# A change to a kernel

A Trainium2 kernel in raw Bass. Each change is traced through the code before it is run; then its result is given, and at the end why.

## The inputs

The reference program's inputs, by name, type and shape:

~~~text
x: float32 [4, 1024, 256]
ctx_768: float32 [4, 77, 192]
L0_xattn_Wq: float32 [256, 512]
L0_xattn_Wk: float32 [192, 512]
L0_xattn_Wv: float32 [192, 512]
L0_xattn_Wo: float32 [512, 256]
L0_xattn_bo: float32 [256]
L0_ffn_gate_w: float32 [256, 8]
L0_ffn_w1: float32 [8, 256, 1024]
L0_ffn_b1: float32 [8, 1024]
L0_ffn_w2: float32 [8, 1024, 256]
L0_ffn_b2: float32 [8, 256]
L1_xattn_Wq: float32 [256, 1024]
L1_xattn_Wk: float32 [192, 1024]
L1_xattn_Wv: float32 [192, 1024]
L1_xattn_Wo: float32 [1024, 256]
L1_xattn_bo: float32 [256]
L1_ffn_Wg: float32 [256, 16]
L1_ffn_bg: float32 [16]
L1_ffn_w1: float32 [16, 256, 256]
L1_ffn_b1: float32 [16, 1]
L1_ffn_w2: float32 [16, 256, 256]
L1_ffn_b2: float32 [16, 1]
L1_ffn_w3: float32 [16, 256, 256]
L1_ffn_b3: float32 [16, 1]
~~~

## The kernel

This version passes the check below. Parts that the changes do not touch are left out, as marked.

~~~python
from contextlib import ExitStack
import concourse.bass as bass
from concourse import mybir
F32 = mybir.dt.float32
F32R = mybir.dt.float32r
U32 = mybir.dt.uint32
ALU = mybir.AluOpType
ACT = mybir.ActivationFunctionType
AX_X = mybir.AxisListType.X
P = 128
B, S, D = 4, 1024, 256
KD = D // P
# ... lines 13 to 15 left out
DH = 64
# ... lines 17 to 24 left out
FT = F0 // P
CHK = 512
NCK = S // CHK
TPC = CHK // P
E1, K1 = 16, 64
# ... lines 30 to 33 left out
class Program:
    def __init__(self, nc, ctx):
        self.nc, self.ctx = nc, ctx
        self.banks = ctx.enter_context(nc.psum_tensor("banks", [P, 8, 512], F32))
        self.bank = [self.banks[:, i, :] for i in range(8)]
# ... lines 39 to 46 left out
        self.stage = self.sb("stage", [P, STAGE])
# ... lines 48 to 50 left out
        self.wg = self.sb("choice_wg", [P, KD, 3 * E1])
        self.bg = self.sb("choice_bg", [P, 1])
        self.first_row = self.sb("choice_first_row", [P, 1])
        self.bias = self.sb("choice_bias", [P, 3, E1])
# ... lines 55 to 61 left out
    def wait_apart(self, engine, sem, value):
        engine.wait_ge(sem, value)
        spare = self.carry[:, self.carries:self.carries + 1]
        if engine is self.nc.vector:
            ins = engine.memset(spare, 0.0)
        else:
            ins = engine.tensor_tensor(spare, self.one[:], self.one[:], ALU.mult)
        self.carries += 1
        return ins
    def load_choice_constants(self, sp, wg_in, bg_in, first_row_in, b1_in, b2_in, b3_in):
# ... lines 72 to 74 left out
        for n, bi in enumerate((b1_in, b2_in, b3_in)):
            sp.dma_start(self.bias[:, n, :], bi.to_broadcast([P, E1])).then_inc(self.bias_in, 16)
    def query_weights(self, layer):
        pairs = HEADS[layer] // 2
        return (self.stage[:, 0:pairs * D].rearrange("p (c n) -> p c n", c=pairs),
                self.stage[:, STAGE // 2:STAGE // 2 + pairs * D].rearrange("p (c n) -> p c n", c=pairs))
    def sb(self, name, shape, dt=F32):
        return self.ctx.enter_context(self.nc.sbuf_tensor(name, shape, dt))
    def sem(self, name):
        return self.ctx.enter_context(self.nc.semaphore(name))
def attention_phase(pr, name, heads, kT, vT, bo_in, load=None, choice_constants=None):
# ... lines 86 to 105 left out
    with ExitStack() as ctx:
        def sb(nm, shape, dt=F32):
            return ctx.enter_context(nc.sbuf_tensor(f"{name}.{nm}", shape, dt))
        def sem(nm):
            return pr.sem(f"{name}_{nm}")
        def reach(engine, semaphore, count):
            if count > 0:
                engine.wait_ge(semaphore, count)
# ... lines 114 to 198 left out
        def by_parity(banks):
            lo, hi = banks
            return pr.banks[:, lo:hi + 1, 0:HALF].rearrange("p o (r j) -> p o r j", j=NC)
# ... lines 202 to 225 left out
        def setup_hi(act, banks, q, j):
            if j < KD:
                return act.activation(g_by_parity(g_hi, q, j), by_parity(banks), ACT.Copy)
            c = V_USES[j - KD]
            return act.activation(v_hi[:, q % 2, c[0]:c[-1] + 1, :].rearrange("p c d -> p (c d)"),
                                  pr.bank[banks[0]][:, 0:len(c) * D], ACT.Copy)
        def setup_lo(dve, banks, q, j):
            if j < KD:
                return dve.tensor_tensor(g_by_parity(g_lo, q, j), by_parity(banks), g_by_parity(g_hi, q, j).bitcast(F32),
                                         ALU.subtract)
            c = V_USES[j - KD]
            part = (slice(None), q % 2, slice(c[0], c[-1] + 1), slice(None))
            return dve.tensor_tensor(v_lo[part].rearrange("p c d -> p (c d)"), pr.bank[banks[0]][:, 0:len(c) * D],
                                     v_hi[part].bitcast(F32).rearrange("p c d -> p (c d)"), ALU.subtract)
        def place_v(act, q, odd):
            b, g = q // groups, q % groups
            lo = DH * odd
            act.activation(vtail[lo:lo + DH, :, odd * TAILS // 2:odd * TAILS // 2 + NC - DH],
                           vT[lo:lo + DH, g * GP:(g + 1) * GP, b * NC + DH:(b + 1) * NC],
                           ACT.Copy).then_inc(vtail_ready, 1)
# ... lines 246 to 263 left out
        def take_rstd(pool, b):
            cols = bass.ts(b, NT)
            pool.wait_ge(bare_ve_done, b + 1 - BARE)
            pool.tensor_tensor(pr.rstd[:, cols], bare_ve[:, b, :], power[:], ALU.pow).then_inc(bare_rstd_done, 1)
            pool.wait_ge(bare_rstd_done, b + 1 - BARE)
            pool.tensor_tensor(pr.shift[:, cols], minus_mean[:, cols], pr.rstd[:, cols], ALU.mult).then_inc(shift_done, 1)
        def normalise(act, u):
            b, _, _, t = place(u)
# ... lines 272 to 274 left out
            act.activation(xn[:, u % 2, :], pr.x[:, i, :], ACT.Identity, scale=pr.rstd[:, i:i + 1],
                           bias=pr.shift[:, i:i + 1]).then_inc(xn_ready, 1)
        with nc.Block() as block:
            @block.sync
            def _(sp):
                if load:
# ... lines 281 to 285 left out
                    for dst, src, done in ((cT[:], halves(ctxT_in), proj_in), (wk, halves(wk_in[0]), proj_in),
# ... lines 287 to 292 left out
                        sp.dma_start(dst, src).then_inc(done, 16)
# ... lines 294 to 300 left out
            def _(pe):
                def project(dst, w, j):
                    for c in range(2):
                        mm = pe.matmul(dst[:, 0:B * NC], w[:, c, bass.ts(j, P)], cT[:, c, :], start=(c == 0), stop=(c == 1))
# ... lines 305 to 320 left out
                for j in range(SETUP):
# ... lines 322 to 325 left out
                    reach(pe, misc_free, FIRST_USES[j][3])
# ... lines 327 to 329 left out
            def _(act):
                def project_copy(n, m, bank):
                    act.wait_ge(proj_done, m + 1 + (OWN if n else 0))
                    kv, j = divmod(m, HEADS[n] // 2)
                    dst = (pr.vT if kv else pr.kT)[n][:, j, :]
                    act.activation(dst, bank[:, 0:B * NC], ACT.Copy, scale=1.0 if kv else DH ** -0.5).then_inc(proj_copied, 1)
# ... lines 336 to 355 left out
            def _(dve):
# ... lines 357 to 370 left out
            def _(pool):
# ... lines 372 to 380 left out
        def _(pe):
# ... lines 382 to 385 left out
            def misc(n, use, banks, before):
# ... lines 387 to 390 left out
                reach(pe, misc_free, before)
# ... lines 392 to 396 left out
            def scores(u):
                _, _, p, t = place(u)
                reach(pe, sub_done, u - 1)
                reach(pe, tail_copied, u - 2)
# ... lines 401 to 409 left out
            def probs_transpose(u):
                pe.wait_ge(mul_done, u + 1)
                pe.wait_ge(sub_done, min(u + 2, UNITS))
                reach(pe, pT_copied, u)
# ... lines 414 to 418 left out
            def attend(u):
                p = place(u)[2]
                pe.wait_ge(pT_lo_done, u + 1)
                reach(pe, res_done, u)
# ... lines 423 to 443 left out
        def _(act):
            def misc(n, use, banks, before):
                act.wait_ge(misc_written, n + 1)
                if use[0] == "prep":
                    t = use[1] % NT
                    ins = act.activation(xT_hi[:, :, bass.ts(t, P)],
                                         pr.bank[banks[0]][:, 0:D].rearrange("p (c t) -> p c t", c=KD), ACT.Copy)
# ... lines 451 to 456 left out
            def probT_copy(u):
                act.wait_ge(tr_done, u + 1)
                reach(act, av_done, u - 1)
                for dst in (pT_hi, pT):
                    ins = act.activation(dst[:, u % 2, FULL * P:PW], tail_bank(u), ACT.Copy)
                ins.then_inc(tail_copied, 1)
                for dst in (pT_hi, pT):
                    ins = act.activation(dst[:, u % 2, 0:FULL * P], probT_bank[:], ACT.Copy)
# ... lines 465 to 484 left out
        def _(dve):
            def misc(n, use, banks, before):
                dve.wait_ge(misc_hi, n + 1)
                if use[0] == "prep":
                    cols = bass.ts(use[1] % NT, P)
                    ins = dve.tensor_tensor(xT_lo[:, :, cols], pr.bank[banks[0]][:, 0:D].rearrange("p (c t) -> p c t", c=KD),
                                            xT_hi[:, :, cols].bitcast(F32), ALU.subtract)
# ... lines 492 to 500 left out
            def score_sub(u):
                dve.wait_ge(max_done, u + 1)
                reach(dve, mul_done, u + 1 - ER)
                m = mx[:, u % 2, :].rearrange("p (a h) -> p a h", a=2).unsqueeze(3).to_broadcast([P, 2, GH // 2, NC])
                dve.tensor_tensor(ex[:, u % ER, 0:GW].rearrange("p (a h j) -> p a h j", a=2, j=NC),
                                  by_head(score_bank[u % 2]), m, ALU.subtract).then_inc(sub_done, 1)
# ... lines 507 to 513 left out
            def residual(u):
                b, _, _, t = place(u)
# ... lines 516 to 520 left out
            def tile_stats(u):
                b, _, _, t = place(u)
                dve.bn_stats(stats[:, t, :], pr.x[:, b * NT + t, :])
            def tile_mean(u):
                _, _, p, t = place(u)
# ... lines 526 to 536 left out
            def batch_mean(u):
                b, _, p, _ = place(u)
# ... lines 539 to 575 left out
        def _(pool):
            def normalise_probs(u):
                pool.wait_ge(rec_done, u + 1)
                reach(pool, tr_done, u - 1)
                e3 = ex[:, u % ER, :].rearrange("p (h j) -> p h j", h=GH)
                now = en[:, u % 2, :]
                for lo, hi, width, part in ((0, DH, DH, now[:, 0:GH * DH]), (DH, NC, TAILS // 2, now[:, GH * DH:PW])):
                    ins = pool.tensor_tensor(part.rearrange("p (h j) -> p h j", j=width)[:, :, 0:hi - lo], e3[:, :, lo:hi],
                                             rc[:, u % 2, :].unsqueeze(2).to_broadcast([P, GH, hi - lo]), ALU.mult)
                ins.then_inc(mul_done, 1)
            def probT_lo(u):
                pool.wait_ge(pT_copied, u + 1)
                pool.tensor_tensor(pT_lo[:, u % 2, :], pT[:, u % 2, :], pT_hi[:, u % 2, :].bitcast(F32),
                                   ALU.subtract).then_inc(pT_lo_done, 1)
            def add_bo(u):
                b, _, _, t = place(u)
# ... lines 592 to 594 left out
            def rstd(u):
                b, _, p, _ = place(u)
# ... lines 597 to 612 left out
def ffn0_phase(pr, gate_in, iota_in, w1_in, b1_in, w2_in, b2_in, next_wqT_in, next_wo_in):
    nc = pr.nc
    JOBS = TOPK0
    PIECES = 8
    W1C = KD * F0
    WC = W1C + FT * D
    PIECE = WC // PIECES
    JH = NCK * FT
    HT = JOBS * JH
    LAG, RING = 2, 4
# ... lines 623 to 627 left out
    with ExitStack() as ctx:
        def sb(nm, shape, dt=F32):
            return ctx.enter_context(nc.sbuf_tensor(f"f0.{nm}", shape, dt))
        def sem(nm):
            return pr.sem(f"f0_{nm}")
        raw = pr.stage
        w_hi = sb("w_hi", [P, JOBS, WC], F32R)
        w_lo = sb("w_lo", [P, JOBS, WC], F32R)
# ... lines 636 to 640 left out
        h_hi = sb("h_hi", [P, RING, CHK], F32R)
        h_lo = sb("h_lo", [P, RING, CHK], F32R)
# ... lines 643 to 679 left out
        w1_in_done, w2_in_done = sem("w1_in"), sem("w2_in")
# ... lines 681 to 684 left out
        h_done, gelu_done, h_hi_done, h_lo_done = sem("h_done"), sem("gelu_done"), sem("h_hi_done"), sem("h_lo_done")
# ... lines 686 to 688 left out
        h_bank = [pr.bank[0], pr.bank[1]]
        y_bank = pr.bank[2:6]
        t_bank = [pr.bank[6], pr.bank[7]]
        PARTS = [(0, 1), (1, B)]
# ... lines 693 to 703 left out
        def y_of(i, t):
            return y_bank[2 * (i // FT % 2) + t // 2][:, bass.ts(t % 2, D)]
# ... lines 706 to 708 left out
        def bodies_of(engine, body):
            body(0, first=True, last=False)
            with engine.Fori(1, B - 1) as b:
                body(b, first=False, last=False)
            body(B - 1, first=False, last=True)
# ... lines 714 to 725 left out
        def _(sp):
# ... lines 727 to 729 left out
            def body(b):
                for j in range(JOBS):
                    e = sp.value_load(pr.route_i[0:1, b, j:j + 1], min_val=0, max_val=E0 - 1)
                    sp.wait_ge(raw_free, b * (JOBS * PIECES) + j * PIECES + 1)
                    sp.dma_start(raw[:, 0:W1C].rearrange("p (c f) -> p c f", c=KD),
                                 w1_in[bass.ds(e, 1)].rearrange("o (c p) f -> p (o c) f", p=P)).then_inc(w1_in_done, 16)
                    sp.dma_start(raw[:, W1C:WC].rearrange("p (c d) -> p c d", c=FT),
                                 w2_in[bass.ds(e, 1)].rearrange("o (c p) d -> p (o c) d", p=P)).then_inc(w2_in_done, 16)
# ... lines 738 to 746 left out
            for dst, src in zip(pr.query_weights(1), (next_wqT_in, next_wo_in)):
                sp.dma_start(dst, src.rearrange("(c p) n -> p c n", p=P)).then_inc(pr.weights_in[1], 16)
# ... lines 749 to 755 left out
        def _(pe):
# ... lines 757 to 762 left out
            def hidden(b, i):
# ... lines 764 to 770 left out
                for kd in range(KD):
                    for wt, xt in ((w_hi, xT_hi), (w_hi, xT_lo), (w_lo, xT_hi)):
                        mm = pe.matmul(h_bank[i % 2][:], w1_of(wt, j, kd, f), xt[:, kd, bass.ts(c, CHK)],
                                       start=(n == 0), stop=(n == 3 * KD - 1))
                        n += 1
                mm.then_inc(h_done, 1)
            def output(b, i):
# ... lines 778 to 783 left out
                for t in range(TPC):
                    n = 0
                    for ht, wt in ((h_hi, w_hi), (h_lo, w_hi), (h_hi, w_lo)):
                        mm = pe.matmul(y_of(i, t), ht[:, i % RING, bass.ts(t, P)], w2_of(wt, j, f),
                                       start=(f == 0 and n == 0 and t % 2 == 0), stop=(f == FT - 1 and n == 2),
                                       skip_group_check=True)
                        n += 1
                mm.then_inc(y_step, 1)
            def route(n, stage):
                lo, hi = PARTS[n]
                if stage == 0:
# ... lines 795 to 800 left out
                    for b in range(lo, hi):
# ... lines 802 to 806 left out
                if stage == 1:
                    pe.wait_ge(routed_copy, 3 * n + 1)
                    for b in range(lo, hi):
# ... lines 810 to 813 left out
                if stage == 2:
                    pe.wait_ge(routed_copy, 3 * n + 2)
                    pe.wait_ge(const_in, 48)
                    for b in range(lo, hi):
# ... lines 818 to 821 left out
            def weighted_b2(n, stage):
                lo, hi = PARTS[n]
                if stage == 0:
                    if n == 0:
                        pe.wait_ge(xT_lo_done, NT + 2)
                    pe.wait_ge(comb_done, hi)
                    for b in range(lo, hi):
                        mm = pe.transpose(t_bank[0][0:E0, bass.ts(b, P)], comb[:, b, :], pr.ident[:])
                    mm.then_inc(combT_done, 1)
                if stage == 1:
                    pe.wait_ge(combT_copied, n + 1)
                    for b in range(lo, hi):
# ... lines 834 to 836 left out
            for stage in range(3):
                route(0, stage)
# ... lines 839 to 841 left out
            def body(b, first, last):
                for i in range(HT + LAG if last else HT):
                    if i < HT:
                        hidden(b, i)
                        if first:
                            for n, at in enumerate((COMBT_AT, COMBT2_AT)):
# ... lines 848 to 851 left out
                        if first and i == NEXT_LN:
# ... lines 853 to 855 left out
                    if i >= LAG or not first:
# ... lines 857 to 859 left out
        def _(act):
            def split_hi(b, piece):
# ... lines 862 to 868 left out
                act.activation(w_hi[:, g % JOBS, bass.ts(q, PIECE)], raw[:, bass.ts(q, PIECE)],
                               ACT.Copy).then_inc(raw_hi, 1)
            def prep(b, t):
                act.wait_ge(xT_written, b * NT + t + 1)
                act.activation(xT_hi[:, :, bass.ts(t % NT, P)],
                               t_bank[t % 2][:, 0:D].rearrange("p (c t) -> p c t", c=KD),
                               ACT.Copy).then_inc(xT_hi_done, 1)
            def gelu(b, i):
# ... lines 877 to 879 left out
                act.wait_ge(h_done, b * HT + i + 1)
                act.wait_ge(h_lo_done, b * HT + i + 1)
                act.activation(hid[:, i % 2, :], h_bank[i % 2][:], ACT.Gelu, bias=b1[:, j, f:f + 1]).then_inc(gelu_done, 1)
            def route(n, stage):
                lo, hi = PARTS[n]
                if stage == 0:
                    act.wait_ge(routed_pe, 3 * n + 1)
                    for b in range(lo, hi):
                        cp = act.activation(row[:, place(b), :], half_of(n, b)[0:1, :], ACT.Copy)
                    cp.then_inc(routed_copy, 1)
                if stage == 1:
                    act.wait_ge(routed_pe, 3 * n + 2)
                    for b in range(lo, hi):
                        cp = act.activation(meanT[:, place(b), :, :].rearrange("p k m -> p (k m)"), half_of(n, b), ACT.Copy,
                                            scale=1.0 / S)
                    cp.then_inc(routed_copy, 1)
                if stage == 2:
                    act.wait_ge(routed_pe, 3 * n + 3)
                    act.activation(lg[:, lo:hi, :].rearrange("p b e -> p (b e)"), t_bank[0][:, lo * E0:hi * E0],
                                   ACT.Copy).then_inc(routed_copy, 1)
                if stage == 3:
                    act.wait_ge(exp_ready, n + 1)
                    act.activation(ez[:, lo:hi, :], ez[:, lo:hi, :], ACT.Exp).then_inc(exp_done, 1)
            def bias_copy(n):
                lo, hi = PARTS[n]
                act.wait_ge(bias_done, n + 1)
                for b in range(lo, hi):
                    cp = act.activation(pr.ffn_bias[:, b, :], half_of(n, b), ACT.Copy)
                cp.then_inc(bias_copied, 1)
            for stage in range(4):
                route(0, stage)
# ... lines 911 to 914 left out
            def body(b, first, last):
                for i in range(HT):
                    gelu(b, i)
                    if first:
                        for n, at in enumerate((COMBT_AT, COMBT2_AT)):
# ... lines 920 to 929 left out
        def _(dve):
# ... lines 931 to 936 left out
            def normalise(b, t):
# ... lines 938 to 940 left out
                dve.tensor_scalar(xn[:, t % 2, :], pr.x[:, b * NT + t, :], pr.mean[:, col], pr.rstd[:, col],
                                  ALU.subtract, ALU.mult).then_inc(xn_ready, 1)
            def prep_lo(b, t):
                dve.wait_ge(xT_hi_done, b * NT + t + 1)
                cols = bass.ts(t % NT, P)
                dve.tensor_tensor(xT_lo[:, :, cols], t_bank[t % 2][:, 0:D].rearrange("p (c t) -> p c t", c=KD),
                                  xT_hi[:, :, cols].bitcast(F32), ALU.subtract).then_inc(xT_lo_done, 1)
            def split_lo(b, piece):
                g, q = divmod(piece, PIECES)
                dve.wait_ge(raw_hi, b * (JOBS * PIECES) + piece + 1)
                cols = bass.ts(q, PIECE)
                dve.tensor_tensor(w_lo[:, g % JOBS, cols], raw[:, cols], w_hi[:, g % JOBS, cols].bitcast(F32),
                                  ALU.subtract).then_inc(raw_free, 1)
            def split_hidden(b, i):
                dve.wait_ge(gelu_done, b * HT + i + 1 + GELU_CR)
                dve.wait_ge(y_step, b * HT + i - RING + 1 + Y_CR)
                dve.tensor_copy(h_hi[:, i % RING, :], hid[:, i % 2, :]).then_inc(h_hi_done, 1)
                dve.wait_ge(h_hi_done, b * HT + i + 1)
                dve.tensor_tensor(h_lo[:, i % RING, :], hid[:, i % 2, :], h_hi[:, i % RING, :].bitcast(F32),
                                  ALU.subtract).then_inc(h_lo_done, 1)
            def residual(b, i):
                j, c, _ = parts(i)
# ... lines 963 to 990 left out
            def route(n, stage):
                lo, hi = PARTS[n]
                part = slice(lo, hi)
                def each(v):
                    return v[:, part].unsqueeze(2).to_broadcast([P, hi - lo, E0])
                if stage == 0:
                    dve.wait_ge(routed_copy, 3 * n + 3)
                    then(dve.tensor_reduce(neg[:, part], lg[:, part, :], AX_X, ALU.max))
                    dve.tensor_tensor(ez[:, part, :], lg[:, part, :], each(neg), ALU.subtract).then_inc(exp_ready, 1)
                if stage == 1:
# ... lines 1001 to 1004 left out
                    for b in range(lo, hi):
                        ins = dve.max(top[:, b, :], probs[:, b, :])
                    then(ins)
                    for b in range(lo, hi):
# ... lines 1009 to 1011 left out
                if stage == 2:
# ... lines 1013 to 1015 left out
                    then(dve.tensor_tensor(pr.route_w[:, part, :], top[:, part, 0:TOPK0],
                                           rpair[:, part].unsqueeze(2).to_broadcast([P, hi - lo, TOPK0]), ALU.mult))
                if stage == 3:
                    for b in range(lo, hi):
# ... lines 1020 to 1023 left out
                    for b in range(lo, hi):
                        dve.tensor_tensor(comb[:, b, :], hit[:, b, 0, :], hit[:, b, 1, :], ALU.add).then_inc(comb_done, 1)
            def combT_copy(n):
                lo, hi = PARTS[n]
                dve.wait_ge(combT_done, n + 1)
                dve.tensor_copy(combT[:, place(lo):place(hi - 1) + 1, :].rearrange("e b p -> e (b p)"),
                                t_bank[0][0:E0, lo * P:hi * P]).then_inc(combT_copied, 1)
# ... lines 1031 to 1039 left out
            for stage in range(2):
                route(0, stage)
# ... lines 1042 to 1045 left out
            for stage in range(2, 4):
                route(0, stage)
            for piece in range(PIECES):
                split_lo(0, piece)
            def body(b, first, last):
                for i in range(HT + LAG_RES + 1 if last else HT):
                    if i < HT:
                        split_hidden(b, i)
                        if first:
                            for n, at in enumerate((COMBT_AT, COMBT2_AT)):
                                if i == at:
                                    combT_copy(n)
                            stage = i - ROUTE_AT - 3
                            if 0 <= stage < 4:
                                route(1, stage)
# ... lines 1061 to 1066 left out
                    if (i >= LAG_RES or not first) and (i - LAG_RES) % FT == FT - 1:
                        residual(b, i - LAG_RES)
                    if not first and STATS_AT <= i < AGGR_AT:
                        tile_stats(b - 1, i - STATS_AT)
                    if not first and i == AGGR_AT:
# ... lines 1072 to 1074 left out
        def _(pool):
# ... lines 1076 to 1082 left out
                pool.tensor_tensor(pr.rstd[:, bass.ts(b, NT)], ve[:], power[:], ALU.pow).then_inc(rstd_done, 1)
            pool.memset(power[:], -0.5).then_inc(rstd_done, 1)
            pool.wait_ge(rstd_done, 1)
            for i in range(NT, B * NT):
                b, t = divmod(i, NT)
                n = i - NT
                r = pr.rstd[:, i:i + 1].to_broadcast([P, D])
                to, xt = acc[:, b - 1, t % 2, :], pr.x[:, i, :]
                if t < 2:
                    ins = pool.tensor_tensor(to, xt, r, ALU.mult)
                else:
                    if t >= 4:
                        pool.wait_ge(pool_acc_done, n - 1)
                    pool.tensor_tensor(scaled[:, t % 2, :], xt, r, ALU.mult).then_inc(scaled_done, 1)
                    pool.wait_ge(scaled_done, (b - 1) * (NT - 2) + t - 1)
                    pool.wait_ge(pool_acc_done, n - 1)
                    ins = pool.tensor_tensor(to, to, scaled[:, t % 2, :], ALU.add)
                ins.then_inc(pool_acc_done, 1)
            pool.wait_ge(bias_copied, 1)
            for t in range(TPC):
                add_bias(0, t)
            def body(b, first, last):
                for t in range(TPC, NT):
                    add_bias(b, t)
                if first:
                    pool.wait_ge(bias_copied, 2)
                if not first:
                    rstd(b - 1)
                if not last:
                    for t in range(NT, NT + TPC):
                        add_bias(b, t)
            bodies_of(pool, body)
def expert_choice_phase(pr, y_out, xn_dram, w1_in, w2_in, w3_in):
    nc = pr.nc
    Q = B // 2
    WC = 3 * KD * D
    GT = Q * P
    R = 4
    XR, FETCH = 8, 6
    HB = B * E1
    TB = 4
    ROUNDS = K1 // 8
    POOL_TILES = (2, 5, 7)
    with ExitStack() as ctx:
        def sb(nm, shape, dt=F32):
            return ctx.enter_context(nc.sbuf_tensor(f"f1.{nm}", shape, dt))
        def sem(nm):
            return pr.sem(f"f1_{nm}")
# ... lines 1131 to 1142 stand in the diff
        left = sb("left", [P, CHK])
        ex = sb("ex", [P, CHK])
        vals = sb("vals", [P, K1])
        idx = sb("idx", [P, K1], U32)
        nmax = sb("nmax", [P, 1])
        tot = sb("tot", [P, 1])
        wide = sb("wide", [P, 4, P])
        pick = sb("pick", [P, HB])
        upper_s = sb("upper_s", [P, 4, HB])
        diff = sb("diff", [P, HB])
        diff_picked = sb("diff_picked", [P, HB])
        best = sb("best", [P, HB])
        nmax_all = sb("nmax_all", [P, HB])
        e_arg = sb("e_arg", [P, 3, HB])
        e_val = sb("e_val", [P, 3, HB])
        z_half = sb("z_half", [P, 2, HB])
        z = sb("z", [P, HB])
        rz = sb("rz", [P, HB])
        yo = sb("yo", [P, R, Q, D])
# ... lines 1162 to 1189 stand in the diff
        t_bank = [pr.bank[2], pr.bank[3], pr.bank[4], pr.bank[5]]
        choice_bank, sums_bank = pr.bank[6], pr.bank[7]
        in_bank = [pr.bank[0], pr.bank[1]]
        h_bank = [[pr.bank[2], pr.bank[3]], [pr.bank[4], pr.bank[5]]]
        y_bank = [pr.bank[6], pr.bank[7]]
        block = ctx.enter_context(nc.Block())
        def by_pool(i):
            return i % NT in POOL_TILES
        def normalise(engine, i, done):
            engine.tensor_scalar(xn[:, i, :], pr.x[:, i, :], pr.mean[:, i:i + 1], pr.rstd[:, i:i + 1],
                                 ALU.subtract, ALU.mult).then_inc(done, 1)
# ... lines 1201 to 1220 stand in the diff
                sp.dma_start(xn_dram[b * S:(b + 1) * S, :].rearrange("(t p) d -> p t d", p=P),
                             xn[:, b * NT:(b + 1) * NT, :]).then_inc(xn_sent, 16)
# ... lines 1223 to 1233 stand in the diff
                pe.wait_ge(xT_copied, (b + 1) * NT)
                cols = slice(0, 2 * E1) if b % 2 else slice(E1, 3 * E1)
                for kd in range(KD):
                    for half in range(NCK):
                        rows0 = HB * half + 2 * E1 * (b // 2)
                        mm = pe.matmul(lg_bank[rows0:rows0 + 2 * E1, :], wg[:, kd, cols],
                                       xT[:, b % 2, kd, bass.ts(half, CHK)], start=(b % 2 == 0 and kd == 0),
                                       stop=(b % 2 == 1 and kd == KD - 1), skip_group_check=True)
                mm.then_inc(logits_done, 1)
            def turn_wide(bank, at, n):
# ... lines 1244 to 1250 stand in the diff
                                          xg[:, e % XR, q, bass.ts(kd, P)], pr.ident[:])
# ... lines 1252 to 1294 stand in the diff
                wait_xn(pe, i)
                reach(pe, xT_copied, i - TB + 1)
                for kd in range(KD):
                    mm = pe.transpose(t_bank[i % TB][:, bass.ts(kd, P)], xn[:, i, bass.ts(kd, P)], pr.ident[:])
                mm.then_inc(tr_done, 1)
                if i >= NT and i % NT == 3:
                    logits(i // NT - 1)
            logits(B - 1)
            pe.wait_ge(wide_act, 2)
            for n in (2, 3):
                mm = turn_wide(sums_bank, n - 2, n)
            mm.then_inc(wide_turned, 1)
            pe.wait_ge(wide_act, 4)
            turn_wide(choice_bank, 1, 1)
            pe.wait_ge(wide_idx, 2)
            turn_wide(choice_bank, 0, 0).then_inc(wide_turned, 1)
            turn(0)
            for s in range(E1 + 2):
                if s + 1 < E1:
                    turn(s + 1)
                if s < E1:
                    layer(s, 0)
                if 1 <= s <= E1:
                    layer(s - 1, 1)
                if s >= 2:
# ... lines 1320 to 1339 stand in the diff
                if t == 0:
# ... lines 1341 to 1354 stand in the diff
                way = slice(None, None, -1) if half else slice(None)
                act.activation(wide[at, 1, :].rearrange("p (a k) -> p a k", a=2),
                               vals[at, way].unsqueeze(1).to_broadcast([HB, 2, K1]), ACT.Copy).then_inc(wide_act, 1)
            act.wait_ge(args_done, 3)
# ... lines 1359 to 1370 stand in the diff
                    relu(s - 1, 1)
        @block.vector
        def _(dve):
            count = [0]
            def then(ins):
# ... lines 1376 to 1392 stand in the diff
                    reach(dve, added[q], 16 * (e - R + 1))
                for q in range(Q):
                    ins = dve.tensor_scalar(yo[:, e % R, q, :], y_bank[e % 2][:, bass.ts(q, D)], bias[:, 2, e:e + 1],
                                            gatew[:, q, e:e + 1], ALU.add, ALU.mult)
                ins.then_inc(y_ready, 1)
            for i in range(B * NT):
                if not by_pool(i):
                    normalise(dve, i, xn_dve)
            dve.wait_ge(const_in, 48)
            dve.wait_ge(logits_done, B)
            then(dve.tensor_scalar(lg[:], lg_bank[:], bg[:, 0:1], None, ALU.add))
            now = lg
            for r in range(ROUNDS):
                cols = bass.ts(r, 8)
                dve.max(vals[:, cols], now[:]).then_inc(vals_done, 1)
                dve.wait_ge(vals_done, r + 1)
                if r == 0:
                    dve.tensor_scalar(nmax[:], vals[:, 0:1], -1.0, None, ALU.mult).then_inc(nmax_done, 1)
                ins = dve.max_index(idx[:, cols], vals[:, cols], now[:])
                if r < ROUNDS - 1:
                    ins = dve.match_replace(left[:], vals[:, cols], now[:], LOWEST)
                then(ins)
                now = left
            for half in range(2):
                at = slice(HB * half, HB * half + HB)
                way = slice(None, None, -1) if half else slice(None)
                dve.tensor_scalar(wide[at, 0, :].rearrange("p (a k) -> p a k", a=2),
                                  idx[at, way].unsqueeze(1).to_broadcast([HB, 2, K1]), first_row[at, 0:1], None,
                                  ALU.add).then_inc(wide_idx, 1)
            dve.wait_ge(wide_turned, 2)
            l_row, l_val = choice_bank[:, 0:HB], choice_bank[:, P:P + HB]
            then(dve.tensor_copy(upper_s[:, 0:2, :],
                                 choice_bank[:, 0:2 * P].rearrange("p (n h c) -> p n h c", n=2, h=2)[:, :, 1, :]))
            u_row, u_val = upper_s[:, 0, :], upper_s[:, 1, :]
            dve.tensor_tensor(pick[:], l_val, u_val, ALU.is_ge)
            then(dve.tensor_tensor(diff[:], l_row, u_row, ALU.subtract))
            then(dve.tensor_tensor(diff_picked[:], diff[:], pick[:], ALU.mult))
            for half in range(2):
                at = slice(K1 * half, K1 * half + K1)
                def of_half(v):
                    return v[at, :].rearrange("p (q h e) -> p q h e", q=Q, h=2)[:, :, half, :]
                dve.tensor_tensor(rows[at, :, :], of_half(u_row), of_half(diff_picked), ALU.add).then_inc(choice_made, 1)
            then(dve.tensor_copy(upper_s[:, 2:4, :],
                                 sums_bank[:, 0:2 * P].rearrange("p (n h c) -> p n h c", n=2, h=2)[:, :, 1, :]))
            l_nmax, l_tot = sums_bank[:, 0:HB], sums_bank[:, P:P + HB]
            u_nmax, u_tot = upper_s[:, 2, :], upper_s[:, 3, :]
            dve.tensor_tensor(nmax_all[:], l_nmax, u_nmax, ALU.min)
            then(dve.tensor_tensor(best[:], l_val, u_val, ALU.max))
            dve.tensor_tensor(e_arg[:, 0, :], best[:], nmax_all[:], ALU.add).then_inc(args_done, 1)
            dve.tensor_tensor(e_arg[:, 1, :], nmax_all[:], l_nmax, ALU.subtract).then_inc(args_done, 1)
            dve.tensor_tensor(e_arg[:, 2, :], nmax_all[:], u_nmax, ALU.subtract).then_inc(args_done, 1)
            dve.wait_ge(exp_done, 2)
            for half, part in enumerate((l_tot, u_tot)):
                ins = dve.tensor_tensor(z_half[:, half, :], part, e_val[:, 1 + half, :], ALU.mult)
            then(ins)
            then(dve.tensor_tensor(z[:], z_half[:, 0, :], z_half[:, 1, :], ALU.add))
            then(dve.reciprocal(rz[:], z[:]))
            for half in range(2):
                at = slice(K1 * half, K1 * half + K1)
                def of_half(v):
                    return v.rearrange("p (q h e) -> p q h e", q=Q, h=2)[:, :, half, :]
# ... lines 1454 to 1471 stand in the diff
                reach(pool, in_T, e - XR + 1)
                for q in range(Q):
                    pool.indirect_dma_start(xg[:, e % XR, q, :], None, xn_dram,
                                            bass.IndirectOffsetOnAxis(ap=rows[:, q, e:e + 1], axis=0)
                                            ).then_inc(xg_in[e % XR], 16)
            def add_out(e):
                pool.wait_ge(y_ready, e + 1)
                for q in range(Q):
                    reach(pool, added[q], 16 * e)
                    pool.indirect_dma_start(y_out.rearrange("b s d -> (b s) d"),
                                            bass.IndirectOffsetOnAxis(ap=rows[:, q, e:e + 1], axis=0),
                                            yo[:, e % R, q, :], None, compute_op=ALU.add).then_inc(added[q], 16)
# ... lines 1484 to 1493 stand in the diff
            for e in range(FETCH):
                fetch(e)
            pool.wait_ge(x_written, 16 * B)
            for e in range(E1):
                add_out(e)
                if e + FETCH < E1:
                    fetch(e + FETCH)
            for q in range(Q):
                pool.wait_ge(added[q], 16 * E1)
def build(nc, x_in, ident_in, iota_in, ctxT_in, a0, gate_in, f0, a1, f1, xn_dram, y_out, upto=9):
    with ExitStack() as ctx:
        pr = Program(nc, ctx)
        wqT, wk, wv, wo, bo = zip(a0, a1)
        attention_phase(pr, "a0", HEADS[0], pr.kT[0], pr.vT[0], bo[0],
                        load=(x_in, ident_in, ctxT_in, wk, wv, wqT[0], wo[0]))
        if upto >= 2:
            ffn0_phase(pr, gate_in, iota_in, *f0, wqT[1], wo[1])
        if upto >= 3:
            wg, bg, first_row, w1, b1, w2, b2, w3, b3 = f1
            attention_phase(pr, "a1", HEADS[1], pr.kT[1], pr.vT[1], bo[1], choice_constants=(wg, bg, first_row, b1, b2, b3))
        if upto >= 4:
            expert_choice_phase(pr, y_out, xn_dram, w1, w2, w3)
        else:
            out_written = pr.sem("out_written")
            with nc.Block() as block:
                @block.sync
                def _(sp):
                    for b in range(B):
                        sp.dma_start(y_out[b].rearrange("(t p) d -> p t d", p=P),
                                     pr.x[:, b * NT:(b + 1) * NT, :]).then_inc(out_written, 16)
                    sp.wait_ge(out_written, 16 * B)
def layout(inputs):
    import numpy as np
    def arr(name):
        return np.asarray(inputs[name])
    def whole(a):
        return np.ascontiguousarray(a)
    out = {
        "x_in": arr("x"),
        "ident_in": np.eye(P, dtype=np.float32),
        "iota_in": whole(np.broadcast_to(np.arange(E0, dtype=np.float32), (P, E0))),
        "ctxT_in": whole(arr("ctx_768").transpose(2, 0, 1).reshape(DC, B * NC)),
        "gate_in": arr("L0_ffn_gate_w"),
        "f0_w1": arr("L0_ffn_w1"),
        "f0_b1": whole(arr("L0_ffn_b1").reshape(E0, FT, P).transpose(0, 2, 1)),
        "f0_w2": arr("L0_ffn_w2"),
        "f0_b2": arr("L0_ffn_b2"),
# ... lines 1541 to 1548 left out
    pad = np.zeros((D, E1), np.float32)
    out["f1_wg"] = np.concatenate([pad, arr("L1_ffn_Wg"), pad], axis=1)
    out["f1_bg"] = np.tile(arr("L1_ffn_bg"), NCK * B).reshape(P, 1)
    out["f1_first_row"] = np.repeat((np.arange(NCK)[:, None] * CHK + np.arange(B) * S).reshape(-1), E1
                                    ).astype(np.float32).reshape(P, 1)
    for n in (1, 2, 3):
        out[f"f1_w{n}"] = arr(f"L1_ffn_w{n}")
        out[f"f1_b{n}"] = arr(f"L1_ffn_b{n}").reshape(1, E1)
    return {k: whole(v) for k, v in out.items()}
def build_all(nc, a, out, upto=9):
    att = [[a[f"a{n}_{w}"] for w in ("wqT", "wk", "wv", "wo", "bo")] for n in (0, 1)]
# ... lines 1560 to 1574 left out
~~~

## The check

Each version is built for the chip and then run in the instruction-level simulator with its race detector on. The run must end, and the outputs must be finite and agree with the reference within bounds. A version can fail by a data race, a semaphore race, a deadlock, NaN or inf, wrong values, a read of memory that it has not written, or a refusal by the build. The simulator fills memory that was never written with NaN and refuses most reads of bytes that still belong to an earlier tile.

## Change 1, to the kernel above

~~~diff
--- before.py
+++ after.py
@@ -1131,12 +1131,9 @@
         def reach(engine, semaphore, count):
             if count > 0:
                 engine.wait_ge(semaphore, count)
-        def raw(e):
-            return pr.stage[:, (e % 2) * WC:(e % 2) * WC + WC]
         rows = sb("rows", [P, Q, E1], U32)
         gatew = sb("gatew", [P, Q, E1])
-        w_hi = sb("w_hi", [P, R, WC], F32R)
-        w_lo = sb("w_lo", [P, R, WC], F32R)
+        w = sb("w", [P, R, WC])
         wg, bg, first_row, bias = pr.wg, pr.bg, pr.first_row, pr.bias
         const_in, bias_in = pr.const_in, pr.bias_in
         lg = sb("lg", [P, CHK])
@@ -1162,28 +1159,20 @@
         with ExitStack() as early:
             xn = early.enter_context(nc.sbuf_tensor("f1.xn", [P, B * NT, D], F32))
             xT = early.enter_context(nc.sbuf_tensor("f1.xT", [P, 2, KD, S], F32))
-        a_his = sb("a_hi", [P, 3, 2, KD * GT], F32R)
-        a_los = sb("a_lo", [P, 3, 2, KD * GT], F32R)
-        act_fs = sb("act_f", [P, 2, 2, KD * GT])
+        acts = sb("acts", [P, 3, 2, KD * GT])
         xg = sb("xg", [P, XR, Q, D])
-        def a_hi(n, e):
-            return a_his[:, n, e % 2, :]
-        def a_lo(n, e):
-            return a_los[:, n, e % 2, :]
-        def act_f(n, e):
-            return act_fs[:, n, e % 2, :]
+        def act_in(n, e):
+            return acts[:, n, e % 2, :]
         xn_dve, xn_pool, xn_sent = sem("xn_dve"), sem("xn_pool"), sem("xn_sent")
         tr_done, xT_copied, logits_done = sem("tr_done"), sem("xT_copied"), sem("logits_done")
-        raw_in = [sem("raw_in0"), sem("raw_in1")]
-        w_hi_done, w_lo_pool, w_lo_dve = sem("w_hi_done"), sem("w_lo_pool"), sem("w_lo_dve")
+        w_in = [sem(f"w_in{n}") for n in range(R)]
         step, vals_done, nmax_done, exp_done = sem("step"), sem("vals_done"), sem("nmax_done"), sem("exp_done")
         wide_act, wide_idx, wide_turned = sem("wide_act"), sem("wide_idx"), sem("wide_turned")
         args_done, choice_made = sem("args_done"), sem("choice_made")
         x_written = sem("x_written")
         xg_in = [sem(f"xg_in{s}") for s in range(XR)]
-        in_T, in_hi, in_lo = sem("in_T"), sem("in_hi"), sem("in_lo")
-        h_done, relu_done, h_hi, h_lo = ([sem(f"{nm}{n}") for n in range(2)]
-                                         for nm in ("h_done", "relu_done", "h_hi", "h_lo"))
+        in_T, in_copied = sem("in_T"), sem("in_copied")
+        h_done, relu_done = ([sem(f"{nm}{n}") for n in range(2)] for nm in ("h_done", "relu_done"))
         y_done, y_ready = sem("y_done"), sem("y_ready")
         added = [sem(f"added{q}") for q in range(Q)]
         lg_bank = pr.bank[0]
@@ -1201,20 +1190,14 @@
         def wait_xn(engine, i):
             engine.wait_ge(xn_dve, sum(not by_pool(v) for v in range(i + 1)))
             reach(engine, xn_pool, sum(by_pool(v) for v in range(i + 1)))
-        def wait_weights(engine, e):
-            if e < R:
-                engine.wait_ge(w_lo_pool, e + 1)
-            else:
-                engine.wait_ge(w_lo_dve, e - R + 1)
         @block.sync
         def _(sp):
             def load_weights(e):
-                if e >= 2:
-                    wait_weights(sp, e - 2)
-                for n, w in enumerate((w1_in, w2_in, w3_in)):
-                    sp.dma_start(raw(e)[:, bass.ts(n, KD * D)].rearrange("p (c o) -> p c o", c=KD),
-                                 w[e].rearrange("(c p) o -> p c o", p=P)).then_inc(raw_in[e % 2], 16)
-            for e in range(2):
+                reach(sp, y_done, e - R + 1)
+                for n, w_ap in enumerate((w1_in, w2_in, w3_in)):
+                    sp.dma_start(w[:, e % R, bass.ts(n, KD * D)].rearrange("p (c o) -> p c o", c=KD),
+                                 w_ap[e].rearrange("(c p) o -> p c o", p=P)).then_inc(w_in[e % R], 16)
+            for e in range(R):
                 load_weights(e)
             for b in range(B):
                 wait_xn(sp, (b + 1) * NT - 1)
@@ -1223,11 +1206,11 @@
             for b in range(B):
                 sp.dma_start(y_out[b].rearrange("(t p) d -> p t d", p=P),
                              pr.x[:, b * NT:(b + 1) * NT, :]).then_inc(x_written, 16)
-            for e in range(2, E1):
+            for e in range(R, E1):
                 load_weights(e)
             sp.wait_ge(bias_in, 48)
-            for s in range(2):
-                sp.wait_ge(raw_in[s], 48 * E1 // 2)
+            for k in range(R):
+                sp.wait_ge(w_in[k], 48 * E1 // R)
         @block.tensor
         def _(pe):
             def logits(b):
@@ -1244,7 +1227,7 @@
                 return pe.transpose(bank[:, bass.ts(at, P)], wide[:, n, :], pr.ident[:])
             def turn(e):
                 pe.wait_ge(xg_in[e % XR], (e // XR + 1) * 16 * Q)
-                reach(pe, in_lo, e - 1)
+                reach(pe, in_copied, e - 1)
                 for kd in range(KD):
                     for q in range(Q):
                         mm = pe.transpose(in_bank[e % 2][:, kd * GT + q * P:kd * GT + q * P + P],
@@ -1252,43 +1235,28 @@
                 mm.then_inc(in_T, 1)
             def weights(e, n, kd, lo, hi):
                 base = (n * KD + kd) * D
-                return w_hi[:, e % R, base + lo:base + hi], w_lo[:, e % R, base + lo:base + hi]
+                return w[:, e % R, base + lo:base + hi]
             def layer(e, n):
-                hi_ready, lo_ready = (in_hi, in_lo) if n == 0 else (h_hi[0], h_lo[0])
                 if n == 0:
-                    wait_weights(pe, e)
-                pe.wait_ge(hi_ready, e + 1)
-                reach(pe, h_lo[n], e - 1)
+                    pe.wait_ge(w_in[e % R], 48 * (e // R + 1))
+                pe.wait_ge(relu_done[0] if n else in_copied, e + 1)
+                reach(pe, relu_done[n], e - 1)
                 dst = h_bank[n][e % 2]
-                ah, al = a_hi(n, e), a_lo(n, e)
-                first = True
                 for m in range(KD):
                     for kd in range(KD):
-                        wh, wl = weights(e, n, kd, m * P, m * P + P)
-                        for w in (wh, wl):
-                            pe.matmul(dst[:, bass.ts(m, GT)], w, ah[:, bass.ts(kd, GT)], start=first, stop=False,
-                                      skip_group_check=True)
-                            first = False
-                pe.wait_ge(lo_ready, e + 1)
-                for m in range(KD):
-                    for kd in range(KD):
-                        wh, _ = weights(e, n, kd, m * P, m * P + P)
-                        mm = pe.matmul(dst[:, bass.ts(m, GT)], wh, al[:, bass.ts(kd, GT)], start=False,
-                                       stop=(kd == KD - 1), skip_group_check=True)
+                        mm = pe.matmul(dst[:, bass.ts(m, GT)], weights(e, n, kd, m * P, m * P + P),
+                                       act_in(n, e)[:, bass.ts(kd, GT)], start=(kd == 0), stop=(kd == KD - 1))
                 mm.then_inc(h_done[n], 1)
             def last_layer(e):
-                pe.wait_ge(h_lo[1], e + 1)
+                pe.wait_ge(relu_done[1], e + 1)
                 reach(pe, y_ready, e - 1)
                 if e == 0:
                     pe.wait_ge(choice_made, 4)
-                ah, al = a_hi(2, e), a_lo(2, e)
                 for q in range(Q):
                     for kd in range(KD):
-                        wh, wl = weights(e, 2, kd, 0, D)
                         cols = slice(kd * GT + q * P, kd * GT + q * P + P)
-                        for i, (x, w) in enumerate(((ah, wh), (al, wh), (ah, wl))):
-                            mm = pe.matmul(y_bank[e % 2][:, bass.ts(q, D)], x[:, cols], w, start=(kd == 0 and i == 0),
-                                           stop=(kd == KD - 1 and i == 2))
+                        mm = pe.matmul(y_bank[e % 2][:, bass.ts(q, D)], act_in(2, e)[:, cols], weights(e, 2, kd, 0, D),
+                                       start=(kd == 0), stop=(kd == KD - 1))
                 mm.then_inc(y_done, 1)
             pe.wait_ge(const_in, 48)
             for i in range(B * NT):
@@ -1320,20 +1288,14 @@
                     last_layer(s - 2)
         @block.scalar
         def _(act):
-            def split_weights(e):
-                act.wait_ge(raw_in[e % 2], 48 * (e // 2 + 1))
-                reach(act, y_done, e - R + 1)
-                act.activation(w_hi[:, e % R, :], raw(e), ACT.Copy).then_inc(w_hi_done, 1)
-            def input_hi(e):
+            def input_copy(e):
                 act.wait_ge(in_T, e + 1)
                 reach(act, h_done[0], e - 1)
-                act.activation(a_hi(0, e), in_bank[e % 2][:], ACT.Copy).then_inc(in_hi, 1)
+                act.activation(act_in(0, e), in_bank[e % 2][:], ACT.Copy).then_inc(in_copied, 1)
             def relu(e, n):
                 act.wait_ge(h_done[n], e + 1)
-                reach(act, h_done[1] if n == 0 else y_done, e - 1)
-                act.activation(a_hi(n + 1, e), h_bank[n][e % 2][:], ACT.Relu, bias=bias[:, n, e:e + 1]).then_inc(h_hi[n], 1)
-                reach(act, h_lo[n], e - 1)
-                act.activation(act_f(n, e), h_bank[n][e % 2][:], ACT.Relu, bias=bias[:, n, e:e + 1]).then_inc(relu_done[n], 1)
+                reach(act, y_done if n else h_done[1], e - 1)
+                act.activation(act_in(n + 1, e), h_bank[n][e % 2][:], ACT.Relu, bias=bias[:, n, e:e + 1]).then_inc(relu_done[n], 1)
             for i in range(B * NT):
                 b, t = divmod(i, NT)
                 act.wait_ge(tr_done, i + 1)
@@ -1341,14 +1303,11 @@
                     reach(act, logits_done, b - 1)
                 act.activation(xT[:, b % 2, :, bass.ts(t, P)], t_bank[i % TB][:, 0:D].rearrange("p (k t) -> p k t", k=KD),
                                ACT.Copy).then_inc(xT_copied, 1)
-            split_weights(0)
             act.wait_ge(nmax_done, 1)
             act.activation(ex[:], lg[:], ACT.Exp, bias=nmax[:], accum_out=tot[:]).then_inc(exp_done, 1)
             act.activation(wide[:, 2, :], nmax[:].to_broadcast([P, P]), ACT.Copy).then_inc(wide_act, 1)
             act.wait_ge(exp_done, 1)
             act.activation(wide[:, 3, :], tot[:].to_broadcast([P, P]), ACT.Copy).then_inc(wide_act, 1)
-            for e in range(1, R):
-                split_weights(e)
             act.wait_ge(vals_done, ROUNDS)
             for half in range(2):
                 at = slice(HB * half, HB * half + HB)
@@ -1359,12 +1318,10 @@
             act.activation(e_val[:], e_arg[:], ACT.Exp).then_inc(exp_done, 1)
             act.wait_ge(xn_sent, 16 * B)
             act.wait_ge(bias_in, 48)
-            input_hi(0)
+            input_copy(0)
             for s in range(E1 + 1):
-                if R <= s + 1 < E1:
-                    split_weights(s + 1)
                 if s + 1 < E1:
-                    input_hi(s + 1)
+                    input_copy(s + 1)
                 if s < E1:
                     relu(s, 0)
                 if s >= 1:
@@ -1376,17 +1333,6 @@
                 count[0] += 1
                 ins.then_inc(step, 1)
                 dve.wait_ge(step, count[0])
-            def weights_lo(e):
-                dve.wait_ge(w_hi_done, e + 1)
-                dve.tensor_tensor(w_lo[:, e % R, :], raw(e), w_hi[:, e % R, :].bitcast(F32),
-                                  ALU.subtract).then_inc(w_lo_dve, 1)
-            def input_lo(e):
-                dve.wait_ge(in_hi, e + 1)
-                dve.tensor_tensor(a_lo(0, e), in_bank[e % 2][:], a_hi(0, e).bitcast(F32), ALU.subtract).then_inc(in_lo, 1)
-            def hidden_lo(e, n):
-                dve.wait_ge(relu_done[n], e + 1)
-                dve.tensor_tensor(a_lo(n + 1, e), act_f(n, e), a_hi(n + 1, e).bitcast(F32),
-                                  ALU.subtract).then_inc(h_lo[n], 1)
             def weigh(e):
                 dve.wait_ge(y_done, e + 1)
                 for q in range(Q):
@@ -1454,18 +1400,8 @@
                 dve.tensor_tensor(gatew[at, :, :], of_half(e_val[at, 0, :]), of_half(rz[at, :]),
                                   ALU.mult).then_inc(choice_made, 1)
             dve.wait_ge(choice_made, 4)
-            input_lo(0)
-            for s in range(E1 + 2):
-                if R <= s + 1 < E1:
-                    weights_lo(s + 1)
-                if s + 1 < E1:
-                    input_lo(s + 1)
-                if s < E1:
-                    hidden_lo(s, 0)
-                if 1 <= s <= E1:
-                    hidden_lo(s - 1, 1)
-                if s >= 2:
-                    weigh(s - 2)
+            for e in range(E1):
+                weigh(e)
         @block.gpsimd
         def _(pool):
             def fetch(e):
@@ -1484,10 +1420,6 @@
             for i in range(B * NT):
                 if by_pool(i):
                     normalise(pool, i, xn_pool)
-            for e in range(R):
-                pool.wait_ge(w_hi_done, e + 1)
-                pool.tensor_tensor(w_lo[:, e % R, :], raw(e), w_hi[:, e % R, :].bitcast(F32),
-                                   ALU.subtract).then_inc(w_lo_pool, 1)
             pool.wait_ge(logits_done, B)
             pool.wait_ge(xn_sent, 16 * B)
             pool.wait_ge(choice_made, 2)
~~~

### Trace

1. The hunks in order.
   - Hunk 1 (1131): drops `raw(e)` on `pr.stage`; F32R `w_hi`, `w_lo` become one F32 `w` of `[P, R, WC]`.
   - Hunk 2 (1162): `a_his`, `a_los`, `act_fs` become F32 `acts` of `[P, 3, 2, KD*GT]`, placed before `xg` in the space freed by `xn` and `xT`; semaphores become `w_in[4]`, `in_copied`, `h_done`, `relu_done`.
   - Hunks 3 and 4 (1201, 1223): `wait_weights` goes; SP loads straight into `w[:, e % R]`, four experts first, then 4 to 15 behind `y_done`; closing waits change.
   - Hunks 5 and 6 (1244, 1252): PE `turn`, `weights`, `layer`, `last_layer` use single F32 products.
   - Hunks 7 to 9 (1320, 1341, 1359): ACT loses the weight splits; `input_copy` and one `relu` remain.
   - Hunks 10 and 11 (1376, 1454): DVE loses the low parts and runs only `weigh`.
   - Hunk 12 (1484): Pool loses the first four `w_lo`.

2. Space and names. WC = 3·2·256 = 1536 floats, so `w` takes 24 KiB where the pair took 48. The early pair takes 32 KiB (`xn`) plus 16 KiB (`xT`); its successors now take 12 + 16 = 28 KiB against 48 before. Nothing grows. The semaphore count falls: four `w_in` and one `in_copied` replace raw, weight, input and hidden semaphores. The name `w` is now a tensor; does an inner loop shadow it? The loader's variable is renamed `w_ap`, and the loop `for w in (wh, wl)` is deleted. `weights` now returns one slice, and both callers use one value. This closes.

3. Placement over freed memory. With stack placement, `acts` covers bytes 0 to 12 KiB of the early area and `xg` 12 to 28 KiB. Formerly `xg` fell at 32 KiB, over `xT`; now it falls over `xn`. Can an indirect fetch overwrite `xn` while it is still read? The readers of `xn` are four DMAs counted by `xn_sent` and the PE transposes. Pool runs `pool.wait_ge(logits_done, B)`, `pool.wait_ge(xn_sent, 16 * B)` and `pool.wait_ge(choice_made, 2)` before `fetch(0)`. The last `logits` waits `xT_copied` = 32, so every transpose has finished. Pool's and DVE's writes of `xn` were awaited by SP in `wait_xn` before the DMAs. For `acts`, ACT waits `xn_sent` 64, then `in_T` 1, which follows all transposes and logits on PE. `acts` and `xg` are therefore ordered behind either early tensor, whichever one they cover.

4. Weight loading at the phase start. SP writes `w` at once over memory of the attention phase. Is that ordered? The shown `normalise` already reads `pr.mean` and `pr.rstd`, made in the previous block by other engines, with no semaphore, and writes `xn` into reused space immediately. The phase boundary therefore orders engines in the passing version, and the old stage load relied on it too. The attention phase's final lines are left out; the visible dependence shows that the boundary itself is an ordering point.

5. Weight ring. Expert 0: three DMAs raise `w_in[0]` to 48; PE `layer(0, 0)` waits 48·(0//4+1) = 48, the full total of all three, so no mixture can satisfy it. The Trainium skill on DMA warns that a shared semaphore for DMAs in flight can pass early unless each slot has its own; here each slot has one, and the wait takes its full sum. Expert 4 reuses slot 0 after `reach(sp, y_done, 1)`, that is after `last_layer(0)`, the final reader; PE completes matmuls in program order, so layers 0 and 1 of expert 0 are finished. Its wait is 96. Expert 9 uses slot 1, needs `y_done` 6, so expert 5 is finished, and PE waits 144. Expert 15 needs `y_done` 12 and uses slot 3, ending at 192. The closing waits are 48·16//4 = 192. Layers 1 and 2 need no new weight wait, because they follow layer 0 of the same expert on PE.

6. Input path. `turn(e)` waits `xg_in[e % 8]` and `in_copied` ≥ e-1, so the copy of e-2 has left bank e%2. `turn(0)` writes bank 0, which was `lg_bank`; the DVE read of it precedes `choice_made`, which precedes the fetch. `input_copy(e)` waits `in_T` e+1 and `h_done[0]` ≥ e-1: expert 2 waits 1, so `layer(0, 0)` has read slot 0 of `acts[0]`. Copy 15 waits 14, so expert 13 has read slot 1.

7. Hidden layers. `layer(e, 0)` waits `in_copied` e+1 and `relu_done[0]` ≥ e-1, freeing `h_bank[0][e%2]`. `layer(e, 1)` waits `relu_done[0]` e+1 and `relu_done[1]` ≥ e-1. `relu(e, 0)` writes `acts[1]` after `h_done[1]` ≥ e-1, so `layer(e-2, 1)` is finished with it. `relu(e, 1)` writes `acts[2]` after `y_done` ≥ e-1, so `last_layer(e-2)` is finished. At e = 7 these counts are 6, meaning expert 5, of the same parity. No two engines meet in one bank: adjacent experts use different banks, and the next same-parity write has the wait above.

8. First use of reused banks. Banks 2 to 5 held transposes; PE waited all 32 `xT_copied`. Banks 6 and 7 held the choice data; `last_layer(0)` waits `choice_made` 4, which follows DVE's reads of both banks through `args_done`, `exp_done` and `then`. Later, `last_layer(e)` waits `y_ready` ≥ e-1. This closes.

9. PSUM accumulation. The new `layer` uses `start=(kd == 0)` in each half m. The Trainium skill on PSUM says a first matmul clears the bits of the whole bank, not its data. Does m = 1's start damage m = 0? Columns 0 to 255 received kd 0 and kd 1 before it and receive nothing afterwards, so their data stay. The second half overwrites, then adds. Each group stops before the next starts, so dropping `skip_group_check` leaves no open group. `last_layer` keeps the same closed sequence per q. Widths are 256 moving columns in a 512-column bank.

10. Operands and values. `acts` and `w` are both F32, and `logits` already multiplies F32 `xT` with F32 `wg`. Three F32R products become one full F32 product, which needs no residuals. Weight indexing is unchanged: base (n·2+kd)·256. ReLU is written once, with the same bias, into the buffer PE reads.

11. Removed waits on other engines. ACT no longer waits for raw weights before Exp, but `nmax_done` orders `lg` and `nmax`. Pool's removed `w_hi_done` waits guarded only its deleted subtractions. Does DVE read `bias[:, 2]` before it arrives? `weigh` waits `y_done`, which follows a ReLU issued after ACT waited `bias_in` 48. `gatew` is covered by `choice_made` 4.

12. Deadlock search.
    - Trip 0: PE does turns 0 and 1, ACT copies both, PE runs `layer(0, 0)`, ACT runs `relu(0, 0)`.
    - Trip 1: `turn(2)` needs `in_copied` 1; ACT's copy 2 needs `h_done[0]` 1; then `layer(1, 0)` and `layer(0, 1)` proceed.
    - Trip 2: `last_layer(0)` follows `relu(0, 1)` from ACT's trip 1, and DVE's `weigh(0)` follows.
    - Trip 7: `turn(8)` reuses `xg` slot 0; `fetch(8)` follows `add_out(2)` and needs `in_T` 1. PE has issued `last_layer(2)` in trip 4, so `y_ready` 3 can arrive.
    - Loads: `layer(4, 0)` in trip 4 needs expert 4, whose load needs `y_done` 1 from trip 2.
    - Tail: trips 16 and 17 leave only `layer(15, 1)`, `last_layer(14)` and `last_layer(15)`. `weigh(15)` waits `added` 16·12, supplied by `add_out(11)`. No cycle appears.

13. Forecast. No fault was found. The riskiest new access is the fetch into `xg` where it now lies over `xn`; `pool.wait_ge(xn_sent, 16 * B)` together with `logits_done` closes it. The direct weight overwrite is closed by `reach(sp, y_done, e - R + 1)`. The version is expected to pass, more slowly perhaps on PE, with the unseen phase boundary as the remaining uncertainty.

Verdict before the run: it passes the check (chance of passing: 92 in 100).

### Result

The version passed the check. It also gave the right result on a Trainium2 chip.

## Why change 1 passed

A near version failed with a data race:

~~~text
PsumBankConflict: PSUM bank conflict (core 0): PE WRITE(banks) and the earlier DVE READ(banks) both use PSUM bank 7, partitions 0-31, and nothing orders them: the earlier instruction is DVE instruction #1473 and engine PE is only synchronized with DVE instructions through #1472.
Prior Instruction I-13750 : DVE TensorTensor wait:S[f1_exp_done]>=2 out=[dt.float32@f1.z_half_set:[[128, 128], [1, 64]]] in=[dt.float32@banks_set+3712:[[4096, 128], [1, 64]], dt.float32@f1.e_val_set+64:[[192, 128], [1, 64]]] op=AluOpType.mult 
[cut]
~~~

From that version to this one:

~~~diff
--- before.py
+++ after.py
@@ -1251,4 +1251,6 @@
                 pe.wait_ge(relu_done[1], e + 1)
                 reach(pe, y_ready, e - 1)
+                if e == 0:
+                    pe.wait_ge(choice_made, 4)
                 for q in range(Q):
                     for kd in range(KD):
~~~

The weakest place is the first use of banks 6 and 7 as `y_bank`. DVE still reads bank 7 as `sums_bank` while it forms `z_half`. The change removes `input_lo` and `hidden_lo`, so the activations now reach PE through ACT alone. ACT waits for `args_done` 3, which orders PE behind the `e_arg` operations but not behind the next DVE instruction, the multiply that reads `l_tot`.

What keeps it right is `pe.wait_ge(choice_made, 4)` in `last_layer` for expert 0. The fourth increment is on the second `gatew` product, and `then` places both products after `rz`, `z` and `z_half`.

The near version lacks that wait. Its message names a DVE multiply that waits for `f1_exp_done` 2 and reads `banks` at offset 3712 = 7·512 + 128, which is `l_tot` in bank 7. PE is synchronized only through DVE #1472, likely the last `e_arg` subtraction. The PE write is likely `last_layer(1)`: expert 1 takes bank 7, and its `reach(pe, y_ready, 0)` waits for nothing.

The kernel before the change also had DVE in the path: `last_layer` waited for `h_lo[1]`, which DVE produced after its own `choice_made` wait. The rule comes from the message and the Trainium skill's PSUM page: two engines must not meet in one bank and quadrant.

The trace in hindsight. The forecast was right. Step 8 decided it: `choice_made` 4 follows DVE's reads of both banks, and the near run shows that the order fails without that wait. Step 13 ranked the fetch over `xn` as the riskiest access; the near run places the thin point at bank 7 instead. Step 4 rested on left-out lines at the phase boundary, and step 3 assumed stack placement. The simulator pass settles both doubts for the checker, and the chip run shows a right result without testing either order by itself.

To carry over. When a change takes an engine out of the data path, check each PSUM bank that this engine read earlier: the next TensorE write into the bank then needs a wait that follows the last such read, as `choice_made` 4 does here.
